# A change to a kernel

A Trainium2 kernel in raw Bass. Each change is traced through the code before it is run; then its result is given, and at the end why.

## The inputs

From the reference program:

~~~python
kernel_name = 'mk_macaron_d2_jaxref_r8_c2bab6'
~~~

The reference program's inputs, by name, type and shape:

~~~text
L0_attn_x: float32 [4, 1024, 128]
L0_attn_qkv_w: float32 [384, 128]
L0_attn_qkv_b: float32 [384]
L0_attn_proj_w: float32 [128, 128]
L0_attn_proj_b: float32 [128]
L0_ffn_W_r: float32 [128, 128]
L0_ffn_W_k: float32 [128, 128]
L0_ffn_W_v: float32 [128, 128]
L0_ffn_mu_r: float32 [128]
L0_ffn_mu_k: float32 [128]
L1_attn_Wq: float32 [128, 128]
L1_attn_bq: float32 [128]
L1_attn_Wk: float32 [128, 128]
L1_attn_bk: float32 [128]
L1_attn_Wv: float32 [128, 128]
L1_attn_bv: float32 [128]
L1_attn_Wo: float32 [128, 128]
L1_attn_bo: float32 [128]
L1_ffn_norm_scale: float32 [128]
L1_ffn_w_router: float32 [8, 128]
L1_ffn_w_up: float32 [8, 512, 128]
L1_ffn_w_down: float32 [8, 128, 256]
~~~

## The kernel

This version passes the check below. Parts that the changes do not touch are left out, as marked.

~~~python
from contextlib import ExitStack
from itertools import chain
import numpy as np
import concourse.bass as bass
from concourse import mybir
F32 = mybir.dt.float32
BF16 = mybir.dt.bfloat16
I32 = mybir.dt.int32
U32 = mybir.dt.uint32
ALU = mybir.AluOpType
ACT_FN = mybir.ActivationFunctionType
AX_X = mybir.AxisListType.X
P = 128
BATCH, SEQ, DIM = 4, 1024, 128
TOKENS = BATCH * SEQ
TILES = TOKENS // P
TPB = SEQ // P
BANK = 512
TPG = BANK // P
GROUPS = TILES // TPG
HEADS, HD = 16, 8
EXPERTS, TOPK, HIDDEN = 8, 2, 256
LN_EPS, RMS_EPS = 1e-5, 1e-6
SLOT_TILES = TOKENS * TOPK // P + EXPERTS - 1
SLOTS = SLOT_TILES * P
EXPERT_COLS = 2 * HIDDEN + HIDDEN // P * DIM
Q_PARTS = (0, 0, 1, 1, 0, 2)
K_PARTS = (0, 1, 0, 1, 2, 0)
QK_ROWS = len(Q_PARTS) * HD
MAX_ROWS = 2
MAX_SCORE = 60.0
STACK = 64
PAIRS = HEADS // 2
HEADS_PER_GROUP = 4
class Step:
    def __init__(self, issue):
        self.issue, self.raises = issue, []
    def then_inc(self, sem, by):
        self.raises.append((sem, by))
class Queue:
    def __init__(self):
        self.steps, self.registers = [], {}
    def put(self, issue):
        self.steps.append(Step(issue))
        return self.steps[-1]
    def issue_all(self, engine):
        for step in self.steps:
            instruction = step.issue(engine)
            for sem, by in step.raises:
                instruction.then_inc(sem, by)
    def only_if(self, flag, body):
        def issue(engine):
            with engine.If(engine.value_load(flag, min_val=0, max_val=1) != 0):
                body.issue_all(engine)
        self.put(issue)
    def wait_ge(self, *a):
        return self.put(lambda e: e.wait_ge(*a))
    def dma_start(self, *a, **k):
        return self.put(lambda e: e.dma_start(*a, **k))
    def indirect_dma_start(self, *a, **k):
        return self.put(lambda e: e.indirect_dma_start(*a, **k))
    def matmul(self, *a, **k):
        return self.put(lambda e: e.matmul(*a, **k))
    def load_offset(self, key, offset):
        def issue(e):
            self.registers[key] = e.value_load(offset, min_val=0, max_val=(EXPERTS - 1) * EXPERT_COLS)
        self.put(issue)
    def matmul_by_expert(self, out, stationary, moving, width, key, start=True, stop=True):
        return self.put(lambda e: e.matmul(out, stationary, moving[:, bass.ds(self.registers[key], width)],
                                           start=start, stop=stop))
    def transpose(self, *a, **k):
        return self.put(lambda e: e.transpose(*a, **k))
    def activation(self, *a, **k):
        return self.put(lambda e: e.activation(*a, **k))
    def memset(self, *a, **k):
        return self.put(lambda e: e.memset(*a, **k))
    def tensor_copy(self, *a, **k):
        return self.put(lambda e: e.tensor_copy(*a, **k))
    def tensor_scalar(self, *a, **k):
        return self.put(lambda e: e.tensor_scalar(*a, **k))
    def tensor_tensor(self, *a, **k):
        return self.put(lambda e: e.tensor_tensor(*a, **k))
    def scalar_tensor_tensor(self, *a, **k):
        return self.put(lambda e: e.scalar_tensor_tensor(*a, **k))
    def tensor_tensor_scan(self, *a, **k):
        return self.put(lambda e: e.tensor_tensor_scan(*a, **k))
    def tensor_reduce(self, *a, **k):
        return self.put(lambda e: e.tensor_reduce(*a, **k))
    def reciprocal(self, *a, **k):
        return self.put(lambda e: e.reciprocal(*a, **k))
    def bn_stats(self, *a, **k):
        return self.put(lambda e: e.bn_stats(*a, **k))
    def bn_aggr(self, *a, **k):
        return self.put(lambda e: e.bn_aggr(*a, **k))
class Program:
    def __init__(self, nc):
        self.sbuf_tensor, self.psum_tensor = nc.sbuf_tensor, nc.psum_tensor
        self.semaphore, self.dram_tensor = nc.semaphore, nc.dram_tensor
        self.tensor, self.vector, self.scalar, self.gpsimd, self.sync = (Queue() for _ in range(5))
    def build(self, nc):
        with nc.Block() as block:
            block.tensor(self.tensor.issue_all)
            block.vector(self.vector.issue_all)
            block.scalar(self.scalar.issue_all)
            block.gpsimd(self.gpsimd.issue_all)
            block.sync(self.sync.issue_all)
class Signal:
    def __init__(self, nc, ctx, name):
        self.sem, self.count, self.name = ctx.enter_context(nc.semaphore(name)), 0, name
    def after(self, instruction, by=1):
        instruction.then_inc(self.sem, by)
        self.count += by
        return (self, self.count)
def wait(engine, *marks):
    for mark in marks:
        if mark is not None:
            engine.wait_ge(mark[0].sem, mark[1])
class Ring:
    def __init__(self, banks):
        self.banks, self.free, self.n = list(banks), [None] * len(banks), -1
    def take(self):
        self.n = (self.n + 1) % len(self.banks)
        return self.n, self.banks[self.n], self.free[self.n]
    def narrow(self, engine, other, banks):
        wait(engine, *self.free)
        wait(other, *self.free)
        self.banks, self.free, self.n = list(banks), [None] * len(banks), -1
class Stage:
    def __init__(self, core, name):
        self.core, self.nc, self.name, self.ctx = core, core.nc, name, ExitStack()
        ctx = core.ctx
        self.pe = Signal(self.nc, ctx, f"{name}_pe")
        self.dve = Signal(self.nc, ctx, f"{name}_dve")
        self.act = Signal(self.nc, ctx, f"{name}_act")
        self.pool = Signal(self.nc, ctx, f"{name}_pool")
        self.dmas = []
    def sbuf(self, name, shape, dtype=F32):
        return self.ctx.enter_context(self.nc.sbuf_tensor(f"{self.name}_{name}", shape, dtype))
    def dma_signal(self, name):
        s = Signal(self.nc, self.core.ctx, f"{self.name}_{name}")
        self.dmas.append(s)
        return s
    def close(self):
        for engine in self.core.engines:
            for s in (self.pe, self.dve, self.act, self.pool, *self.dmas):
                if s.count:
                    wait(engine, (s, s.count))
        self.ctx.close()
PRODUCT, LONG_PRODUCT, OTHER = "uses the tensor engine", "fills the time of two such pieces", "uses others only"
class Side:
    def __init__(self):
        self.work = []
        self.rest = 0
    def add(self, work, first=False):
        one = [work, next(work)]
        self.work.insert(0 if first else len(self.work), one)
        return one
    def piece(self, one):
        try:
            one[1] = next(one[0])
        except StopIteration:
            self.work.remove(one)
    def run(self):
        products = 0
        for one in self.work[:2]:
            kind = one[1]
            if kind != OTHER:
                products += 1
                if self.rest or products > 1:
                    continue
            self.piece(one)
            if kind == LONG_PRODUCT:
                self.rest = 2
        self.rest = max(0, self.rest - 1)
    def finish(self, one):
        while one in self.work:
            self.piece(one)
    def finish_all(self):
        while self.work:
            self.finish(self.work[0])
class Core:
    def __init__(self, nc, ctx):
        self.nc, self.ctx = nc, ctx
        self.engines = (nc.tensor, nc.vector, nc.scalar, nc.gpsimd, nc.sync)
    def sbuf(self, name, shape, dtype=F32):
        return self.ctx.enter_context(self.nc.sbuf_tensor(name, shape, dtype))
def take_statistics(core, st, group, ready):
    wait(core.nc.vector, ready)
    for t in range(group * TPG, (group + 1) * TPG):
        m = st.dve.after(core.nc.vector.bn_stats(out=core.stats[:, t, :], in_=core.x[:, t, :]))
    wait(core.nc.vector, m)
    for t in range(group * TPG, (group + 1) * TPG):
        st.dve.after(core.nc.vector.bn_aggr(out=core.moments[:, t, :], in_=core.stats[:, t, :]))
def norm_factors(core, st, with_rms=False):
    nc = core.nc
    V = nc.vector
    var, std, fix = (st.sbuf(f"ln_{k}", [P, TILES]) for k in ("var", "std", "fix"))
    st.rstd = st.sbuf("rstd", [P, TILES])
    def chained(instruction):
        m = st.dve.after(instruction)
        wait(V, m)
        return m
    def inverse_root(m, out):
        wait(nc.scalar, m)
        m = st.act.after(nc.scalar.activation(std[:, :], var[:, :], ACT_FN.Sqrt))
        wait(V, m)
        chained(V.reciprocal(out, std[:, :]))
        chained(V.tensor_tensor(fix[:, :], var[:, :], out, ALU.mult))
        chained(V.tensor_tensor(fix[:, :], fix[:, :], out, ALU.mult))
        chained(V.tensor_scalar(fix[:, :], fix[:, :], -0.5, 1.5, ALU.mult, ALU.add))
        return chained(V.tensor_tensor(out, out, fix[:, :], ALU.mult))
# ... lines 212 to 214 left out
        st.scale_rms = st.sbuf("rms_scale", [P, TILES])
# ... lines 216 to 220 left out
def normalised(core, st, group, out, factors_ready, free=None):
    V = core.nc.vector
    wait(V, factors_ready, free)
    for i in range(TPG):
        t = group * TPG + i
        m = st.dve.after(V.tensor_scalar(out[:, i, :], core.x[:, t, :], core.moments[:, t, 0:1], st.rstd[:, t:t + 1],
                                         ALU.subtract, ALU.mult))
    return m
def to_channels(core, st, ring, source, ready, out, engine):
    nc = core.nc
    slot, bank, free = ring.take()
    wait(nc.tensor, free, ready)
    for i in range(TPG):
        m = nc.tensor.transpose(core.ps[:, bank, i * P:(i + 1) * P], source[:, i, :], core.ident[:, :])
# ... lines 235 to 242 left out
def channel_mix(core, name, w, mu_r, mu_k):
    nc = core.nc
    T, V, A, G = nc.tensor, nc.vector, nc.scalar, nc.gpsimd
    st = Stage(core, name)
    ring = Ring(range(8))
    m_factors = norm_factors(core, st)
    xt = st.sbuf("xt", [P, BATCH, 1 + SEQ])
    m_zero = st.pool.after(G.memset(xt[:, :, 0:1], 0.0))
    rest = st.sbuf("rest", [P, 2])
# ... lines 252 to 259 left out
    NB = 2
# ... lines 261 to 265 left out
        slot, bank, free = ring.take()
# ... lines 267 to 279 left out
    def normalise(g):
        if g < GROUPS:
            m_xn[g] = normalised(core, st, g, xn[:, g % NB, :, :], m_factors, m_xn_read.get(g - NB))
    def turn(g):
        if g < GROUPS:
            b, at = g // 2, (g % 2) * BANK
            m_xn_read[g], m_xt[g] = to_channels(core, st, ring, xn[:, g % NB, :, :], m_xn[g],
                                                xt[:, b, 1 + at:1 + at + BANK], "act")
# ... lines 288 to 290 left out
    for g in range(GROUPS):
        b, at = g // 2, (g % 2) * BANK
        turn(g + 1)
        slot, bank, free = ring.take()
# ... lines 295 to 301 left out
        slot, bank, free = ring.take()
        wait(T, free)
        for i in range(TPG):
            o = core.ps[:, bank, i * P:(i + 1) * P]
            T.matmul(o, xt[:, b, 1 + at + i * P:1 + at + (i + 1) * P], mixed[:, 0, :], start=True, stop=False)
            m = T.matmul(o, xt[:, b, at + i * P:at + (i + 1) * P], mixed[:, 1, :], start=False, stop=True)
        m = st.pe.after(m)
        wait(A, m, m_value_free.get(g - NB))
# ... lines 310 to 319 left out
def project_group(core, st, ring, heads_out, ready, group, weights, bias_rows, scratch, scratch_free):
    nc = core.nc
    T, V = nc.tensor, nc.vector
    slot, bank, free = ring.take()
# ... lines 324 to 328 left out
    m = ring.free[slot] = st.dve.after(V.tensor_copy(scratch, core.ps[:, bank, :]))
    yield PRODUCT
    slot, bank, free = ring.take()
    wait(T, free, m)
    for i in range(TPG):
        m = T.matmul(core.ps[:, bank, i * P:(i + 1) * P], scratch[:, i * P:(i + 1) * P], weights, start=True, stop=True)
    m_scratch = m = st.pe.after(m)
    xg = core.x[:, group * TPG:(group + 1) * TPG, :]
# ... lines 337 to 340 left out
    m_added = st.pool.after(nc.gpsimd.tensor_tensor(xg, xg, bias_rows[:, None, :].broadcast_to([P, TPG, DIM]), ALU.add))
    return m_read, m_scratch, m_added
def load_stacks(core, signal, parts, qk, stack):
    for s in range(2):
        for row, part in enumerate(K_PARTS if qk else Q_PARTS):
            src = parts[qk, part].rearrange("(r s d) t -> s d r t", s=2, d=HD)[s]
            rows = slice(s * STACK + row * HD, s * STACK + (row + 1) * HD)
            m = signal.after(core.nc.sync.dma_start(stack[rows, s, :, :] if qk else stack[rows, :, :], src), 16)
    return m
def softmax_attention(core, w, dram):
    nc = core.nc
    T, V, A, G, S = nc.tensor, nc.vector, nc.scalar, nc.gpsimd, nc.sync
    st = Stage(core, "attn")
    VW = HD + 1
    HALVES = SEQ // BANK
    LAG, NP = 2, 3
    HEAD_GROUPS = HEADS // HEADS_PER_GROUP
    SCORE_BANKS, PV_BANK, AUX_BANKS = ((0, 1), (2, 3), (4, 5)), 6, (7,)
    qs = st.sbuf("q_stack", [P, 2, PAIRS, SEQ], BF16)
    ks = st.sbuf("k_stack", [P, 2, 2, PAIRS, SEQ], BF16)
    v = st.sbuf("v", [P, 2, TPB, HEADS, VW])
    probs = st.sbuf("probs", [P, NP, HEADS_PER_GROUP * BANK])
    xn = st.sbuf("xn", [P, TPG, DIM])
    xt = st.sbuf("xt", [P, SEQ])
    t_cos, t_sin = (st.sbuf(k, [P, BANK]) for k in ("t_cos", "t_sin"))
    roped, square = (st.sbuf(k, [P, 2, BANK]) for k in ("roped", "square"))
    parts = st.sbuf("parts", [P, 2, 3, BANK], BF16)
    k_norms = st.sbuf("k_norms", [P, HALVES])
    k_top, k_of = st.sbuf("k_top", [P, 1]), st.sbuf("k_of", [P, HEADS])
    q_norm = st.sbuf("q_norm", [P, TPB, HEADS])
    upper, lower, width, neg_max = (st.sbuf(k, [P, HEADS, TPB]) for k in ("upper", "lower", "width", "neg_max"))
    lowest = st.sbuf("lowest", [P, 1])
    wide = st.sbuf("wide", [P, BATCH], I32)
    half_max = st.sbuf("half_max", [P, HEADS, TPB, HALVES])
    max_parts = st.sbuf("max_parts", [P, 2, P], BF16)
# ... lines 376 to 383 left out
    m_factors = norm_factors(core, st)
    wait(V, core.m_rope)
    def blank_stacks(buffer):
        ones = float(np.frombuffer(np.array([0x3F80, 0x3F80], np.uint16).tobytes(), np.float32)[0])
        def fill(rows, stacks, value):
            m = st.pool.after(G.memset(stacks[rows].rearrange("p r t -> p (r t)").bitcast(F32), value))
            wait(G, m)
            return m
        fill(slice(0, P), qs[:, buffer, :, :], 0.0)
        for s in range(2):
            fill(slice((1 - s) * STACK, (2 - s) * STACK), ks[:, buffer, s, :, :], 0.0)
            m = fill(slice(s * STACK + 32, (s + 1) * STACK), ks[:, buffer, s, :, :], ones)
        return m
    m_blank = {0: blank_stacks(0)}
    ring = Ring(range(8))
    own_head = core.own_block[:, :].rearrange("p (h c) -> p h c", c=HD + 1)[:, :, 0]
    m_stack_free, m_v_free = [None, None], [None, None]
    m_stack, m_v, m_max, m_xt = {}, {}, {}, {}
    m_xn_read, m_xt_read, m_squared, m_parts_stored = {}, None, [None, None], [None, None]
    m_norms = None
    def rows_in(b):
        for half in range(HALVES):
            g = HALVES * b + half
            m = normalised(core, st, g, xn[:, :, :], m_factors, m_xn_read.get(g - 1))
            yield PRODUCT
            wait(V, m_xt_read)
            m_xn_read[g], m_xt[b, half] = to_channels(core, st, ring, xn[:, :, :], m,
                                                      xt[:, half * BANK:(half + 1) * BANK], "dve")
    def project(b):
        turns = [(qk, half) for qk in range(2) for half in range(HALVES)]
        m_rotated, m_square = {}, {}
        def rotate(i):
            nonlocal m_xt_read
            qk, half = turns[i]
            cols = slice(half * BANK, (half + 1) * BANK)
            for which in range(2):
                yield LONG_PRODUCT
                slot, bank, free = ring.take()
                wait(T, free, m_xt[b, half])
                m = m_xt_read = st.pe.after(T.matmul(core.ps[:, bank, :], w["qk"][:, 2 * qk + which, :], xt[:, cols],
                                                     start=True, stop=True))
                wait(V, m, m_rotated.get(i - 1))
                table, dst = ((core.cos, t_cos), (core.sin, t_sin))[which]
                m = ring.free[slot] = st.dve.after(V.scalar_tensor_tensor(
                    dst[:, :], core.ps[:, bank, :], w["qk_bias"][:, 2 * qk + which:2 * qk + which + 1],
                    table[:, cols], ALU.add, ALU.mult))
            wait(G, m)
            m_rotated[i] = st.pool.after(G.tensor_tensor(roped[:, i % 2, :], t_cos[:, :], t_sin[:, :], ALU.add))
        def split(i):
            qk, half = turns[i]
            cols = slice(half * BANK, (half + 1) * BANK)
            k = i % 2
            wait(V, m_rotated[i], m_squared[k])
            m = m_square[i] = st.dve.after(V.tensor_tensor(square[:, k, :], roped[:, k, :], roped[:, k, :], ALU.mult))
            wait(V, m, m_parts_stored[k])
            for part in range(3):
                m = st.dve.after(V.tensor_copy(parts[:, k, part, :], roped[:, k, :]))
                wait(V, m)
                if part < 2:
                    m = st.dve.after(V.tensor_tensor(roped[:, k, :], roped[:, k, :], parts[:, k, part, :], ALU.subtract))
                    wait(V, m)
            wait(S, m, m_stack.get(b - 2))
            m_parts_stored[k] = parts_dma[k].after(
                S.dma_start(dram["parts"][b % 2, qk, :, :, cols].rearrange("k p t -> p k t"), parts[:, k, :, :]), 16)
        def norms(i):
            nonlocal m_norms
            qk, half = turns[i]
            k = i % 2
            slot, bank, free = ring.take()
            wait(T, free, m_square[i])
            if qk:
                m = m_squared[k] = st.pe.after(T.matmul(core.ps[:, bank, :], core.same_head[:, :], square[:, k, :],
                                                        start=True, stop=True))
                wait(V, m, m_norms)
                m_norms = ring.free[slot] = st.dve.after(V.tensor_reduce(k_norms[:, half:half + 1],
                                                                        core.ps[:, bank, :], AX_X, ALU.max))
                return
            for j in range(TPG):
                m = T.matmul(core.ps[:, bank, j * HEADS:(j + 1) * HEADS], square[:, k, j * P:(j + 1) * P], own_head,
                             start=True, stop=True)
            m = m_squared[k] = st.pe.after(m)
            wait(V, m)
            m_norms = ring.free[slot] = st.dve.after(V.tensor_copy(
                q_norm[:, half * TPG:(half + 1) * TPG, :].rearrange("p t h -> p (t h)"),
                core.ps[:, bank, 0:TPG * HEADS]))
        yield from rotate(0)
        for i in range(len(turns)):
            if i + 1 < len(turns):
                yield from rotate(i + 1)
            yield OTHER
            split(i)
            yield LONG_PRODUCT if turns[i][0] else PRODUCT
            norms(i)
            if i % HALVES == HALVES - 1:
                fill_stacks(b, turns[i][0])
    def values(b):
        nonlocal m_xt_read
        wait(V, m_v_one)
        for half in range(HALVES):
            yield LONG_PRODUCT
            slot, bank, free = ring.take()
            wait(T, free, m_xt[b, half])
            for i in range(TPG):
                at = half * BANK + i * P
                m = T.matmul(core.ps[:, bank, i * P:(i + 1) * P], xt[:, at:at + P], w["v"], start=True, stop=True)
            m_xt_read = m = st.pe.after(m)
            wait(V, m, m_v_free[b % 2])
            m_v[b] = ring.free[slot] = st.dve.after(V.tensor_tensor(
                v[:, b % 2, half * TPG:(half + 1) * TPG, :, 0:HD],
                core.ps[:, bank, :].rearrange("p (t h d) -> p t h d", t=TPG, h=HEADS),
                w["v_bias"].rearrange("p (h d) -> p h d", h=HEADS)[:, None, :, :].broadcast_to([P, TPG, HEADS, HD]),
                ALU.add))
    def fill_stacks(b, qk):
        wait(S, *m_parts_stored, m_stack_free[b % 2], m_blank[b % 2])
        m_stack[b] = load_stacks(core, stack_dma[b % 2], dram["parts"][b % 2], qk,
                                 (ks[:, b % 2, :, :, :] if qk else qs[:, b % 2, :, :]))
    def true_maxima(b):
        pe, dve = Signal(nc, core.ctx, f"max_pe{b}"), Signal(nc, core.ctx, f"max_dve{b}")
        products, reductions = Queue(), Queue()
        turns = [(pair, qt, s, half) for pair in range(PAIRS) for qt in range(TPB) for s in range(2)
                 for half in range(HALVES)]
        m_reduced = {}
        for i, (pair, qt, s, half) in enumerate(turns):
            rows = slice(s * STACK, s * STACK + QK_ROWS)
            bank = AUX_BANKS[i % len(AUX_BANKS)]
            wait(products, m_reduced.get(i - len(AUX_BANKS)))
            m = pe.after(products.matmul(core.ps[:, bank, :], qs[rows, b % 2, pair, qt * P:(qt + 1) * P],
                                         ks[rows, b % 2, s, pair, half * BANK:(half + 1) * BANK], start=True, stop=True))
            wait(reductions, m)
            m_reduced[i] = dve.after(reductions.tensor_reduce(half_max[:, 2 * pair + s, qt, half:half + 1],
                                                              core.ps[:, bank, :], AX_X, ALU.max))
        wait(reductions, m_reduced[len(turns) - 1])
        m = dve.after(reductions.tensor_reduce(
            neg_max[:, :, :].rearrange("p h q -> p (h q)"), half_max[:, :, :, :].rearrange("p h q k -> p (h q) k"),
            AX_X, ALU.max, negate=True))
        wait(products, m)
        return products, reductions
    def chained(instruction):
        m = st.dve.after(instruction)
        wait(V, m)
        return m
    def shifts(b):
        SAMPLE = BANK // (HEADS_PER_GROUP * TPB)
        yield PRODUCT
        wait(V, m_norms)
        chained(V.tensor_reduce(k_top[:, :], k_norms[:, :], AX_X, ALU.max))
        m = chained(V.tensor_scalar(k_of[:, :], own_head, k_top[:, 0:1], 1.0 / HD, ALU.mult, ALU.mult))
        slot, bank, free = ring.take()
        wait(T, free, m)
        m = st.pe.after(T.matmul(core.ps[:, bank, 0:HEADS], core.ones_f[:, :], k_of[:, :], start=True, stop=True))
        wait(V, m)
        ring.free[slot] = chained(V.tensor_tensor(
# ... lines 536 to 538 left out
        for s, first in ((s, first) for s in range(2) for first in range(0, PAIRS, HEADS_PER_GROUP)):
            yield PRODUCT
            slot, bank, free = ring.take()
            wait(T, free, m_stack[b])
# ... lines 543 to 561 left out
        slot, bank, free = ring.take()
# ... lines 563 to 567 left out
        products, reductions = true_maxima(b)
# ... lines 569 to 571 left out
        slot, bank, free = ring.take()
        m = st.pe.after(T.transpose(core.ps[:, bank, 0:P], neg_max[:, :, :].rearrange("p h q -> p (h q)"),
                                    core.ident[:, :]))
        wait(V, m, (max_store, max_store.count) if max_store.count else None)
        chained(V.tensor_copy(max_parts[:, 0, :], core.ps[:, bank, 0:P]))
        m = ring.free[slot] = st.dve.after(V.tensor_tensor(max_parts[:, 1, :], core.ps[:, bank, 0:P],
# ... lines 578 to 581 left out
        for s in range(2):
            first = s * STACK + QK_ROWS
            src = dram["maxima"][b].rearrange("k (r s j) q -> s k r (j q)", s=2, j=TPB)[s]
            m_max[b] = max_load.after(S.dma_start(qs[first:first + MAX_ROWS, b % 2, :, :], src), 16)
    def prepare(b, pause):
        yield from rows_in(b)
        yield from project(b)
        yield from values(b)
        for _ in range(pause):
            yield OTHER
        yield from shifts(b)
# ... lines 593 to 596 left out
    def scores_and_exp(n, b, group, half, kt):
        if kt == group == half == 0:
            wait(T, m_max[b])
        for e in range(2):
            k = (2 * n + e) % len(SCORE_BANKS)
            pair = 2 * group + e
            wait(T, slot_free[k])
            for s in range(2):
                m = T.matmul(core.ps[:, SCORE_BANKS[k][s], :], ks[:, b % 2, s, pair, kt * P:(kt + 1) * P],
                             qs[:, b % 2, pair, half * BANK:(half + 1) * BANK], start=True, stop=True)
            m = m_stack_free[b % 2] = st.pe.after(m)
            wait(A, m, m_pv.get(n - NP) if e == 0 else None)
            slot_free[k] = st.act.after(A.activation(
                probs[:, n % NP, 2 * e * BANK:2 * (e + 1) * BANK],
                core.ps[:, SCORE_BANKS[k][0]:SCORE_BANKS[k][1] + 1, :].rearrange("p a n -> p (a n)"), ACT_FN.Exp,
                scale=HD ** -0.5))
        m_exp[n] = slot_free[k]
    def weighted_sums(n, b, group, half, kt):
        wait(T, m_exp[n], *((m_v[b], pv_free[0]) if kt == 0 else ()))
        for j in range(HEADS_PER_GROUP):
            m = T.matmul(core.ps[32 * j:32 * j + VW, PV_BANK, :], v[:, b % 2, kt, HEADS_PER_GROUP * group + j, :],
                         probs[:, n % NP, j * BANK:(j + 1) * BANK], start=kt == 0, stop=kt == TPB - 1)
        m_pv[n] = m_v_free[b % 2] = st.pe.after(m)
        if kt == TPB - 1:
            side.add(divide(m_pv[n], b, group, half), first=True)
    def divide(m, b, group, half):
        k = (HALVES * group + half) % 2
        wait(V, m, m_sums_read[k])
        m = pv_free[0] = st.dve.after(V.tensor_copy(sums[:, k, :], core.ps[:, PV_BANK, :]))
        yield PRODUCT
        slot, bank, free = ring.take()
        wait(T, m, free)
# ... lines 629 to 633 left out
        m = st.dve.after(V.reciprocal(inv[:, k, :, :], got[:, :, :, HD]))
        wait(V, m, m_heads_read[half] if group == 0 else None)
        out = heads_out[:, half, :, group * 32:(group + 1) * 32].rearrange("p t (j d) -> p t j d", d=HD)
        m = ring.free[slot] = st.dve.after(V.tensor_tensor(
            out, got[:, :, :, 0:HD], inv[:, k, :, :, None].broadcast_to([P, TPG, HEADS_PER_GROUP, HD]), ALU.mult))
        if group == HEAD_GROUPS - 1:
            yield PRODUCT
            g = HALVES * b + half
            m_heads_read[half], m_scratch[0], m = yield from project_group(
                core, st, ring, heads_out[:, half, :, :], m, g, w["proj"], w["proj_bias"], scratch[:, :], m_scratch[0])
            yield OTHER
            yield OTHER
            take_statistics(core, st, g, m)
    for _ in prepare(0, 0):
        pass
    ring.narrow(T, V, AUX_BANKS)
    m_pv_zero = st.dve.after(V.memset(core.ps[:, PV_BANK, :], 0.0))
    wait(T, m_pv_zero)
    m_blank[1] = blank_stacks(1)
    side, ahead = Side(), None
    steps = [(b, group, half, kt) for b in range(BATCH) for group in range(HEAD_GROUPS) for half in range(HALVES)
             for kt in range(TPB)]
    for n in range(len(steps) + LAG):
        if n < len(steps):
            if steps[n][1:] == (0, 0, 0):
                side.finish(ahead)
                b = steps[n][0]
                ahead = side.add(prepare(b + 1, 10)) if b + 1 < BATCH else None
            scores_and_exp(n, *steps[n])
        if n >= LAG:
            weighted_sums(n - LAG, *steps[n - LAG])
        side.run()
    side.finish_all()
    st.close()
def experts(core, name, w, dram):
    nc = core.nc
    T, V, A, G, S = nc.tensor, nc.vector, nc.scalar, nc.gpsimd, nc.sync
    st = Stage(core, name)
    SCORE = 7
    ring = Ring(range(SCORE))
    m_factors = norm_factors(core, st, with_rms=True)
    xl, xr = st.sbuf("xl", [P, TILES, DIM]), st.sbuf("xr", [P, TILES, DIM])
    token_dma = st.dma_signal("token_store")
    rows = dram["tokens"].rearrange("(t p) c -> p t c", p=P)
    NX = 3
    xrt = st.sbuf("xrt", [P, NX, BANK])
    m_xl, m_xrt, m_score = {}, {}, {}
    def router(g):
        wait(T, m_xrt[g])
        for i in range(TPG):
            at = (g * TPG + i) * EXPERTS
            m = T.matmul(core.ps[:, SCORE, at:at + EXPERTS], xrt[:, g % NX, i * P:(i + 1) * P], w["router"],
                         start=True, stop=True)
        m_score[g] = st.pe.after(m)
    def normalise(g):
        if g < GROUPS:
            m_xl[g] = normalised(core, st, g, xl[:, g * TPG:(g + 1) * TPG, :], m_factors)
    normalise(0)
    normalise(1)
    for g in range(GROUPS):
        tiles = slice(g * TPG, (g + 1) * TPG)
        normalise(g + 2)
        wait(A, m_xl[g])
# ... lines 697 to 708 left out
    def wide(k, dtype=F32):
        return st.sbuf(k, N8, dtype)
    def bc(narrow):
        return narrow[:, :, None].broadcast_to(N8)
    def v_(instruction):
        m = st.dve.after(instruction)
        wait(V, m)
        return m
    score, key, scored2 = wide("score"), wide("key"), wide("scored2")
# ... lines 718 to 736 left out
    both = wide("both", BF16)
# ... lines 738 to 796 left out
    CHUNK = 16
# ... lines 798 to 803 left out
    CR, CT = [P, CHUNK, P], [P, CHUNK, SLOT_TILES]
    for k in range(TILES * TOPK // CHUNK):
# ... lines 806 to 815 left out
        m_weight = st.pool.after(G.tensor_tensor(tile_value[:, k % 2, :, 1, :], tile_hot[:, k % 2, :, :],
                                                 weight_c[:, :, None].broadcast_to(CT), ALU.mult))
        wait(T, m_row, m_weight, free_l if k == 0 else None)
        for i in range(CHUNK):
            n = k * CHUNK + i
# ... lines 821 to 839 left out
    NG, NB = 6, 3
# ... lines 841 to 847 left out
    XT, UP, HT, DOWN = (0, 1), (2, 3), (4, 5), (6, 7)
# ... lines 849 to 852 left out
    def gather(j):
        wait(G, m_xt.get(j - NG))
        m_g[j] = gather_dma[j % NG].after(G.indirect_dma_start(
            out=gathered[:, j % NG, :], out_offset=None, in_=dram["tokens"],
            in_offset=bass.IndirectOffsetOnAxis(ap=src_i[:, j:j + 1], axis=0)), 16)
    def turn(j):
        wait(T, m_g[j], m_gt.get(j - 2))
        m_xt[j] = st.pe.after(T.transpose(core.ps[:, XT[j % 2], 0:P], gathered[:, j % NG, :], core.ident[:, :]))
        wait(V, m_xt[j], m_up.get(j - NB))
        m_gt[j] = st.dve.after(V.tensor_copy(gt[:, j % NB, :], core.ps[:, XT[j % 2], 0:P]))
    def up(j):
        wait(T, m_gt[j], m_h.get(j - 2), m_silu.get(j - 2))
        bank = UP[j % 2]
        m_up[j] = st.pe.after(T.matmul_by_expert(core.ps[:, bank, :], gt[:, j % NB, :], w["all"], 2 * HIDDEN, j))
        wait(A, m_up[j], m_h.get(j - NB))
        m_silu[j] = st.act.after(A.activation(silu[:, j % NB, :], core.ps[:, bank, HIDDEN:2 * HIDDEN], ACT_FN.Silu))
        wait(V, m_silu[j], m_htp.get(j - NB))
        m_h[j] = st.dve.after(V.tensor_tensor(h[:, j % NB, :], core.ps[:, bank, 0:HIDDEN], silu[:, j % NB, :], ALU.mult))
    def turn_hidden(j):
        wait(T, m_h[j], m_ht.get(j - 2))
        bank = HT[j % 2]
        for k in range(2):
            m = T.transpose(core.ps[:, bank, k * P:(k + 1) * P], h[:, j % NB, k * P:(k + 1) * P], core.ident[:, :])
        m_htp[j] = st.pe.after(m)
        wait(A, m_htp[j], m_down.get(j - NB))
        m_ht[j] = st.act.after(A.activation(ht[:, j % NB, :], core.ps[:, bank, 0:HIDDEN], ACT_FN.Copy))
    def down(j):
        wait(T, m_ht[j], m_y.get(j - 2))
        bank = DOWN[j % 2]
        for k in range(2):
            m = T.matmul_by_expert(core.ps[:, bank, 0:DIM], ht[:, j % NB, k * P:(k + 1) * P],
                                   w["all"][:, 2 * HIDDEN + k * DIM:], DIM, j, start=k == 0, stop=k == 1)
        m_down[j] = st.pe.after(m)
        free = (scatter_dma[j % NG], scatter_dma[j % NG].count) if j >= NG else None
        wait(A, m_down[j], free)
        m_y[j] = st.act.after(A.activation(y[:, j % NG, :], core.ps[:, bank, 0:DIM], ACT_FN.Copy,
                                           scale=listed[:, 1, j:j + 1]))
    def scatter(j):
        wait(G, m_y[j])
        scatter_dma[j % NG].after(G.indirect_dma_start(
            out=dram["routed"], out_offset=bass.IndirectOffsetOnAxis(ap=dst_i[:, j:j + 1], axis=0),
            in_=y[:, j % NG, :], in_offset=None), 16)
    AHEAD = 4
# ... lines 896 to 920 left out
    NK = 4
# ... lines 922 to 936 left out
def linear_attention(core, w, dram):
    nc = core.nc
    T, V, A, G, S = nc.tensor, nc.vector, nc.scalar, nc.gpsimd, nc.sync
    st = Stage(core, "lin")
    VW, PAD = HD + 1, P // HEADS_PER_GROUP
    HEAD_GROUPS = HEADS // HEADS_PER_GROUP
    SCORE_BANKS, OUT_BANKS, AUX_BANKS = (0, 1, 2, 3), (4, 5), (6, 7)
    NQ, NS = 3, 5
# ... lines 945 to 950 left out
    xn, xt = st.sbuf("xn", [P, 2, TPG, DIM]), st.sbuf("xt", [P, 2, BANK])
    z, e, ln, rest = (st.sbuf(n, [P, 2, BANK]) for n in ("z", "e", "ln", "rest"))
    parts = st.sbuf("parts", [P, 2, 3, BANK], BF16)
    scores = st.sbuf("scores", [P, NS, BANK])
    state, update = st.sbuf("state", [P, 2, HEADS, VW]), st.sbuf("update", [P, 2, HEADS, VW])
# ... lines 956 to 962 left out
    def blank_stacks(n):
        G.memset(ks[:, n, :, :, :].rearrange("p s r t -> p (s r t)").bitcast(F32), 0.0)
        return st.pool.after(G.memset(qs[:, n, :, :].rearrange("p r t -> p (r t)").bitcast(F32), 0.0))
    m_blank = {0: blank_stacks(0)}
    for bank in OUT_BANKS:
# ... lines 968 to 977 left out
    m_xn_read, m_xt_read, m_rest_read, m_k_read, m_parts = {}, {}, {}, {}, {}
# ... lines 979 to 981 left out
    m_group_end = {}
    def prepare(g):
        n = g % NQ
        m = normalised(core, st, g, xn[:, g % 2, :, :], m_factors, m_xn_read.get(g - 2))
        yield PRODUCT
        wait(A, m_xt_read.get(g - 2))
        m_xn_read[g], m_xt = to_channels(core, st, ring, xn[:, g % 2, :, :], m, xt[:, g % 2, :], "act")
        yield PRODUCT
# ... lines 990 to 1003 left out
        slot, bank, free = ring.take()
# ... lines 1005 to 1008 left out
        m_xt_read[g] = m = st.pe.after(m)
# ... lines 1010 to 1015 left out
        engine, done = (G, V), (st.pool, st.dve)
# ... lines 1017 to 1026 left out
        for i in (1, 0):
            wait(engine[i], *m_rest[i])
            m = done[i].after(engine[i].tensor_tensor(rest[:, i, :], ln[:, i, :], rest[:, i, :], ALU.add))
            wait(V, m, m_group_end.get(g - NQ) if i == 0 else m_k_read.get(g - 2))
            m_value[i] = m_rest_read[g, i] = st.dve.after(V.scalar_tensor_tensor(
                dst[i], z[:, i, :], 0.0, rest[:, i, :], ALU.max, ALU.add))
            yield OTHER
        m_q[g] = m_value[0]
        def rounded(i, part):
            if part == 0:
                wait(A, (parts_dma[i], parts_dma[i].count) if parts_dma[i].count else None)
            wait(A, m_value[i])
            m_part[i] = st.act.after(A.activation(parts[:, i, part, :], rest[:, i, :] if part else dst[i], ACT_FN.Copy))
        def less(i, part):
            wait(engine[i], m_part[i], m_rest_read[g, i])
            m_value[i] = done[i].after(engine[i].tensor_tensor(
                rest[:, i, :], rest[:, i, :] if part else dst[i], parts[:, i, part, :], ALU.subtract))
        def stored(i):
            m_parts_made[g, i] = m_part[i]
            wait(S, m_part[i], m_stack.get(g - NQ))
            m_parts[g, i] = parts_dma[i].after(S.dma_start(dram["lin_parts"][n, i].rearrange("k p t -> p k t"),
                                                           parts[:, i, :, :]), 16)
# ... lines 1049 to 1053 left out
        slot, bank, free = ring.take()
# ... lines 1055 to 1076 left out
    def fill_stacks(g):
        wait(S, m_parts[g, 0], m_parts[g, 1], m_group_scored.get(g - NQ), m_blank[g % NQ])
        n = g % NQ
        for qk, stack in ((0, qs[:, n, :, :]), (1, ks[:, n, :, :, :])):
            m_stack[g] = load_stacks(core, stack_dma[n], dram["lin_parts"][n], qk, stack)
    m_masked, m_av, m_inter, m_state = {}, {}, {}, {}
    score_free, out_free = [None] * len(SCORE_BANKS), [None] * 2
    def own_scores(n, g, c, gr):
        bank = SCORE_BANKS[n % len(SCORE_BANKS)]
        wait(T, score_free[n % len(SCORE_BANKS)], m_stack[g] if c == gr == 0 else None)
        by_act = n % 2
        tokens = slice(c * P, (c + 1) * P)
# ... lines 1089 to 1097 left out
        engine = A if by_act else V
        wait(engine, m, m_av.get(n - NS))
        if by_act:
            m = st.act.after(A.activation(scores[:, n % NS, :], core.ps[:, bank, :], ACT_FN.Relu))
# ... lines 1102 to 1107 left out
    def weighted_sums(n, g, c, gr):
        u = g * TPG + c
        out = core.ps[:, OUT_BANKS[u % 2], gr * P:(gr + 1) * P]
        first = u % TPB == 0
        wait(T, out_free[u % 2] if gr == 0 else None, None if first else m_state[u], m_q[g])
        if not first:
            for j in range(HEADS_PER_GROUP):
                m = T.matmul(out[PAD * j:PAD * j + VW, :], state[:, u % 2, gr * HEADS_PER_GROUP + j, :],
                             q[:, g % NQ, c * P:(c + 1) * P], start=True, stop=False)
            m_inter[u] = st.pe.after(m)
        wait(T, m_masked[n], m_v[g])
        for j in range(HEADS_PER_GROUP):
            m = T.matmul(out[PAD * j:PAD * j + VW, :], v[:, g % NQ, c, gr * HEADS_PER_GROUP + j, :],
                         scores[:, n % NS, j * P:(j + 1) * P], start=first, stop=True)
        m_av[n] = m_group_end[g] = st.pe.after(m)
# ... lines 1123 to 1126 left out
        slot, bank, free = ring.take()
# ... lines 1128 to 1141 left out
    def finish(u, n):
        g, c = divmod(u, TPG)
        wait(V, m_av[n], m_sums_read.get(u - 2))
        m = out_free[u % 2] = st.dve.after(V.tensor_copy(sums[:, u % 2, :], core.ps[:, OUT_BANKS[u % 2], :]))
        yield PRODUCT
        slot, bank, free = ring.take()
        wait(T, m, free)
        for i in range(HEAD_GROUPS):
            mm = T.transpose(core.ps[:, bank, i * P:(i + 1) * P], sums[:, u % 2, i * P:(i + 1) * P], core.ident[:, :])
        m = m_sums_read[u] = st.pe.after(mm)
        got = core.ps[:, bank, :].rearrange("p (h c) -> p h c", c=PAD)
        wait(V, m)
        m = st.dve.after(V.reciprocal(inv[:, u % 2, :], got[:, :, HD]))
        wait(V, m, m_heads_read.get(g - 2))
        m = ring.free[slot] = st.dve.after(V.tensor_tensor(
            heads_out[:, g % 2, c, :].rearrange("p (h d) -> p h d", h=HEADS), got[:, :, 0:HD],
            inv[:, u % 2, :, None].broadcast_to([P, HEADS, HD]), ALU.mult))
        if c == TPG - 1:
            yield PRODUCT
            marks = yield from project_group(core, st, ring, heads_out[:, g % 2, :, :], m, g, w["qkvo"][:, 3, :],
                                             w["o_bias"], scratch[:, :], m_scratch[0])
            m_heads_read[g], m_scratch[0], m_added[g] = marks
            yield OTHER
            yield OTHER
            take_statistics(core, st, g, m_added[g])
# ... lines 1167 to 1176 left out
    LAG, START = 3, 1
    side, ahead = Side(), None
# ... lines 1179 to 1195 left out
def macaron_kernel(bass_nc, t, stages=6, first=0):
    nc = Program(bass_nc)
    with ExitStack() as ctx:
        core = Core(nc, ctx)
        S, V, G = nc.sync, nc.vector, nc.gpsimd
        core.x = core.sbuf("x", [P, TILES, DIM])
        core.ps = ctx.enter_context(nc.psum_tensor("ps", [P, 8, BANK], F32))
        load = Stage(core, "load")
        done = load.dma_signal("in")
        def loaded(name, shape, dtype=F32):
            buf = core.sbuf("c_" + name, shape, dtype)
            done.after(nc.scalar.dma_start(buf[:], t[name]), 16)
            return buf
# ... lines 1209 to 1213 left out
        core.ident = loaded("ident", [P, P])
        mix_w = loaded("mix_w", [P, 3, DIM])
        mus = loaded("mus", [P, 2])
        core.causal = loaded("causal", [P, P])
        core.own_block = loaded("own_block", [P, HEADS * (HD + 1)])
        core.head_in_4 = loaded("head_in_4", [P, HEADS_PER_GROUP])
        core.slot_tile = loaded("slot_tile", [P, SLOT_TILES])
        core.spare_row = loaded("spare_row", [P, SLOT_TILES])
        core.iota_p = loaded("iota_p", [P, P])
        core.lane1 = loaded("lane1", [P, 1])
        core.same_head = loaded("same_head", [P, P])
        core.rev_expert = loaded("rev_expert", [P, EXPERTS])
        core.number1 = loaded("number1", [P, TILES * TOPK])
# ... lines 1227 to 1236 left out
        core.before = core.sbuf("before_bf", [P, P], BF16)
        core.ones_bf = core.sbuf("ones_bf", [P, P], BF16)
        core.ones_f = core.sbuf("ones_f", [P, P])
        load.pool.after(G.memset(core.ones_f[:, :], 1.0))
        core.stats = core.sbuf("stats", [P, TILES, 6])
        core.moments = core.sbuf("moments", [P, TILES, 2])
        core.zeros = core.sbuf("zeros", [P, TILES * EXPERTS])
# ... lines 1244 to 1251 left out
        dram = {
            "parts": nc.dram_tensor("qk_parts", [2, 2, 3, P, SEQ], BF16, kind="Internal").ap(),
            "lin_parts": nc.dram_tensor("lin_qk_parts", [3, 2, 3, P, BANK], BF16, kind="Internal").ap(),
            "maxima": nc.dram_tensor("row_maxima", [BATCH, 2, P, P], BF16, kind="Internal").ap(),
            "tokens": nc.dram_tensor("tokens", [TOKENS, DIM], F32, kind="Internal").ap(),
            "routed": nc.dram_tensor("routed", [TOKENS * TOPK + SLOTS, DIM], F32, kind="Internal").ap(),
        }
        mix = [mix_w[:, i, :] for i in range(3)]
        with ExitStack() as rope_ctx:
            core.cos = rope_ctx.enter_context(nc.sbuf_tensor("cos", [P, SEQ], F32))
            core.sin = rope_ctx.enter_context(nc.sbuf_tensor("sin", [P, SEQ], F32))
# ... lines 1263 to 1273 left out
        with ExitStack() as late:
            expert_w = late.enter_context(nc.sbuf_tensor("expert_w", [P, EXPERTS, EXPERT_COLS], F32))
# ... lines 1276 to 1296 left out
def constants():
# ... lines 1298 to 1307 left out
    return {
        "cos": np.tile(cos.T, (HEADS, 1)).astype(f), "sin": np.tile((sin * sign).T, (HEADS, 1)).astype(f),
# ... lines 1310 to 1314 left out
        "slot_tile": np.tile(ar(SLOT_TILES, dtype=f), (P, 1)), "spare_row": spare.astype(f),
        "iota_p": np.tile(ar(P, dtype=f), (P, 1)), "lane1": ar(1, P + 1, dtype=f)[:, None],
        "number1": (ar(TILES * TOPK)[None, :] * P + ar(P)[:, None] + 1).astype(f),
        "same_head": (head[:, None] == head[None, :]).astype(f),
        "rev_expert": np.tile(ar(EXPERTS, 0, -1, dtype=f), (P, 1)),
    }
def layout(i):
# ... lines 1322 to 1324 left out
    a = {k: np.asarray(v) for k, v in i.items()}
    def cols(*ws):
        return c(np.stack([w.T for w in ws], axis=1))
    def rows(*bs):
        return c(np.broadcast_to(np.stack(bs)[None], (P, len(bs), DIM)))
# ... lines 1330 to 1344 left out
def kernel(**inputs):
    import concourse.bacc as _bacc
    from concourse.bass_utils import run_bass_kernel_spmd as _run
    nc = _bacc.Bacc("TRN2", target_bir_lowering=False, num_devices=1)
    arrays = {**layout(inputs), **constants()}
    t = {n: nc.dram_tensor("in_" + n, a.shape, mybir.dt.from_np(a.dtype), kind="ExternalInput").ap()
         for n, a in arrays.items()}
    t["out"] = nc.dram_tensor("out_0", (TOKENS, DIM), F32, kind="ExternalOutput").ap()
    macaron_kernel(nc, t)
    r = _run(nc, [{"in_" + n: a for n, a in arrays.items()}], core_ids=[0])
    return r.results[0]["out_0"].reshape(BATCH, SEQ, DIM)
~~~

## The check

Each version is built for the chip and then run in the instruction-level simulator with its race detector on. The run must end, and the outputs must be finite and agree with the reference within bounds. A version can fail by a data race, a semaphore race, a deadlock, NaN or inf, wrong values, a read of memory that it has not written, or a refusal by the build. The simulator fills memory that was never written with NaN and refuses most reads of bytes that still belong to an earlier tile. The race detector takes semaphore waits and drains, with what follows from them, as order. Queue order serves between TensorE's matmuls and transposes, except in the row-tile case below; on another engine it does not order a compute instruction's write after an earlier compute instruction's read, whatever the distance. It also counts as data races, when nothing orders them, two engines on one PSUM bank and 32-partition quadrant, reads included; two matmuls from different row tiles of one tiling mode into one bank and quadrant; and two Pool instructions in which different Q7 cores both read or both write the same 16 partitions, the cores being counted from each operand's start partition. A wait on an engine's compute instruction covers its earlier compute instructions. Most reads of SBUF or PSUM bytes last written under another tensor's name are refused, padding included.

## Change 1, to the kernel above

~~~diff
--- before.py
+++ after.py
@@ -146,11 +146,10 @@
                 if s.count:
                     wait(engine, (s, s.count))
         self.ctx.close()
-PRODUCT, LONG_PRODUCT, OTHER = "uses the tensor engine", "fills the time of two such pieces", "uses others only"
+PRODUCT, SAME_BANK, OTHER = "uses the tensor engine", "goes on with the bank of its last piece", "uses others only"
 class Side:
     def __init__(self):
         self.work = []
-        self.rest = 0
     def add(self, work, first=False):
         one = [work, next(work)]
         self.work.insert(0 if first else len(self.work), one)
@@ -161,17 +160,14 @@
         except StopIteration:
             self.work.remove(one)
     def run(self):
+        works = sorted(self.work, key=lambda one: one[1] != SAME_BANK)[:2]
         products = 0
-        for one in self.work[:2]:
-            kind = one[1]
-            if kind != OTHER:
+        for one in works:
+            if one[1] != OTHER:
                 products += 1
-                if self.rest or products > 1:
+                if products > 1:
                     continue
             self.piece(one)
-            if kind == LONG_PRODUCT:
-                self.rest = 2
-        self.rest = max(0, self.rest - 1)
     def finish(self, one):
         while one in self.work:
             self.piece(one)
@@ -353,6 +349,7 @@
     st = Stage(core, "attn")
     VW = HD + 1
     HALVES = SEQ // BANK
+    PAUSE = 0
     LAG, NP = 2, 3
     HEAD_GROUPS = HEADS // HEADS_PER_GROUP
     SCORE_BANKS, PV_BANK, AUX_BANKS = ((0, 1), (2, 3), (4, 5)), 6, (7,)
@@ -396,6 +393,7 @@
         return m
     m_blank = {0: blank_stacks(0)}
     ring = Ring(range(8))
+    PIECES = (slice(0, BANK // 2), slice(BANK // 2, BANK))
     own_head = core.own_block[:, :].rearrange("p (h c) -> p h c", c=HD + 1)[:, :, 0]
     m_stack_free, m_v_free = [None, None], [None, None]
     m_stack, m_v, m_max, m_xt = {}, {}, {}, {}
@@ -417,11 +415,14 @@
             qk, half = turns[i]
             cols = slice(half * BANK, (half + 1) * BANK)
             for which in range(2):
-                yield LONG_PRODUCT
+                yield PRODUCT
                 slot, bank, free = ring.take()
                 wait(T, free, m_xt[b, half])
-                m = m_xt_read = st.pe.after(T.matmul(core.ps[:, bank, :], w["qk"][:, 2 * qk + which, :], xt[:, cols],
-                                                     start=True, stop=True))
+                for piece in PIECES:
+                    if piece.start:
+                        yield SAME_BANK
+                    m = m_xt_read = st.pe.after(T.matmul(core.ps[:, bank, piece], w["qk"][:, 2 * qk + which, :],
+                                                         xt[:, cols][:, piece], start=True, stop=True))
                 wait(V, m, m_rotated.get(i - 1))
                 table, dst = ((core.cos, t_cos), (core.sin, t_sin))[which]
                 m = ring.free[slot] = st.dve.after(V.scalar_tensor_tensor(
@@ -449,11 +450,15 @@
             nonlocal m_norms
             qk, half = turns[i]
             k = i % 2
+            yield PRODUCT
             slot, bank, free = ring.take()
             wait(T, free, m_square[i])
             if qk:
-                m = m_squared[k] = st.pe.after(T.matmul(core.ps[:, bank, :], core.same_head[:, :], square[:, k, :],
-                                                        start=True, stop=True))
+                for piece in PIECES:
+                    if piece.start:
+                        yield SAME_BANK
+                    m = m_squared[k] = st.pe.after(T.matmul(core.ps[:, bank, piece], core.same_head[:, :],
+                                                            square[:, k, piece], start=True, stop=True))
                 wait(V, m, m_norms)
                 m_norms = ring.free[slot] = st.dve.after(V.tensor_reduce(k_norms[:, half:half + 1],
                                                                         core.ps[:, bank, :], AX_X, ALU.max))
@@ -472,18 +477,19 @@
                 yield from rotate(i + 1)
             yield OTHER
             split(i)
-            yield LONG_PRODUCT if turns[i][0] else PRODUCT
-            norms(i)
+            yield from norms(i)
             if i % HALVES == HALVES - 1:
                 fill_stacks(b, turns[i][0])
     def values(b):
         nonlocal m_xt_read
         wait(V, m_v_one)
         for half in range(HALVES):
-            yield LONG_PRODUCT
+            yield PRODUCT
             slot, bank, free = ring.take()
             wait(T, free, m_xt[b, half])
             for i in range(TPG):
+                if i == TPG // 2:
+                    yield SAME_BANK
                 at = half * BANK + i * P
                 m = T.matmul(core.ps[:, bank, i * P:(i + 1) * P], xt[:, at:at + P], w["v"], start=True, stop=True)
             m_xt_read = m = st.pe.after(m)
@@ -658,7 +664,7 @@
             if steps[n][1:] == (0, 0, 0):
                 side.finish(ahead)
                 b = steps[n][0]
-                ahead = side.add(prepare(b + 1, 10)) if b + 1 < BATCH else None
+                ahead = side.add(prepare(b + 1, PAUSE)) if b + 1 < BATCH else None
             scores_and_exp(n, *steps[n])
         if n >= LAG:
             weighted_sums(n - LAG, *steps[n - LAG])
~~~

### Trace

1. Hunks in order.
- Constants: `LONG_PRODUCT` goes, `SAME_BANK` comes, and `Side.rest` goes.
- `Side.run`: sorts works so that one at `SAME_BANK` leads, takes two, and allows one tensor piece per run. `rest` is gone.
- `PAUSE = 0`, `PIECES` = columns 0:256 and 256:512.
- `rotate`: one 512-column matmul becomes two of 256 into one ring bank, with a yield between. Touches `xt`, `m_xt_read`, `st.pe`.
- `norms`: becomes a generator with its own `yield PRODUCT`. The qk=1 matmul is split the same way. Touches `square`, `m_squared`, `k_norms`.
- `project`: `yield from norms(i)`.
- `values`: yields after two of its four matmuls.
- The main loop passes `PAUSE` for 10.

2. Can another work take bank 7 while a generator stands at `SAME_BANK`? After `ring.narrow(T, V, AUX_BANKS)` the ring has one slot. `take()` returns `free[0]`, and `ring.free[slot]` is updated only after the V read is issued. A take in the gap would get a stale mark and overwrite the first half.
- Trip A: work = [divide at PRODUCT, ahead at PRODUCT]. Divide runs; ahead counts `products` = 2 and is skipped.
- Trip B: divide at OTHER, ahead at PRODUCT. Divide's piece runs, then ahead takes bank 7, issues columns 0:256 and stops at `SAME_BANK`. In the next run the sort key False puts ahead first; a divide at PRODUCT would make 2 and be skipped. Ahead issues 256:512, the V read, and sets `ring.free[0]`.
- Trip C: ahead alone at SAME_BANK, then `weighted_sums` does `side.add(divide(...), first=True)`. The `next(work)` inside add runs only the V copy of bank 6, up to divide's first `yield PRODUCT`, with no take. The sort again puts ahead in front.
Within one run, ahead leading at PRODUCT and stopping at SAME_BANK leaves `products` = 1, so a second PRODUCT is barred by `if products > 1`.

3. Can an OTHER piece take a bank? The printed OTHER pieces are `split(i)`, which ends at the new `yield PRODUCT` at the head of `norms`, and divide's two OTHER pieces ending in `take_statistics`. After `norms`, `fill_stacks` queues DMAs and the next `rotate` yields PRODUCT before its take. `values` and `shifts` also yield PRODUCT before taking. With the pause at 0, `values` runs straight into the `yield PRODUCT` of `shifts`. No bank is taken from an OTHER piece.

4. Do `finish` and `finish_all` bypass the guard? `side.finish(ahead)` drives ahead itself, so a half-filled bank 7 is completed by its owner. A divide left behind stands between completed takes: its printed takes set `ring.free[slot]` before the next yield. `finish_all` starts with `self.work[0]`, but in batch 3 `ahead` is None and the earlier preparation was finished at that batch's first step, so only divides remain. Inside `project_group` and `shifts` some lines are left out; their printed takes complete within a piece.

5. Is the split PSUM write right? Both matmuls use `start=True, stop=True` on disjoint columns. The Trainium skill's PSUM page says that first_mm clears written bits over the whole bank but not data, so columns 0:256 survive the second matmul; nothing accumulates there. Both halves use the same full row tile. T waits `free` before piece one, so no V read of bank 7 is open. V waits the second mark on `st.pe`; matmuls complete in order (the tensor engine page), which covers the first half. `xt[:, cols][:, piece]` has 256 columns and `core.ps[:, bank, piece]` 256, so shapes agree; with half=1, piece=1 the columns are 768:1024.

6. `values`: the yield comes at i=2, after blocks 0 and 1. `m` after i=3 covers all four, and `m_xt_read` is set then. Could `xt` be overwritten in the gap? Only `rows_in` writes `xt`, and only one preparation is alive, because `finish(ahead)` precedes the next `add`. In `rotate`, `m_xt_read` ends at the second piece. Closed.

7. `norms` state over yields: for qk=1, i=2, k=0, `m_squared[0]` is first the mark of piece 0 and then of piece 1. The next reader of `m_squared[0]` is `split(0)` of the next batch, after piece 1. The bare `return` ends the generator, and the qk=0 path falls through to four matmuls and a copy. `square` is not rewritten in between since `split` follows in the same generator.

8. Do earlier pieces read marks too soon? `values(b+1)` waits `m_v_free[(b+1)%2]`, whose last user is the sums of batch b-1, issued two steps late, at steps 0 and 1 of batch b. Side pieces per run are at most one for ahead: `rows_in` takes 2, `rotate(0)` 4 and `rotate(1)` 4, plus more turns, so `values` starts well after step 1. `fill_stacks` uses `m_stack_free[(b+1)%2]`; all scores of b-1 were issued before the add. `dram["parts"]` writes wait `m_stack.get(b-2)`, unchanged.

9. Can a divide now be delayed until its marks are stale? `m_sums_read[k]` and `heads_out` reuse come 16 steps later, scratch reuse 8 steps later. Divide stands first in `work` and yields only to one SAME_BANK piece, after which ahead is at PRODUCT and divide wins, or at OTHER and both run. A last-group divide has a handful of pieces, with at most about one lost run after each, so its scratch mark is set in time.

10. Deadlock? Each wait in the changed code names a mark already issued, such as `m`, `free`, `m_norms` or `m_rotated.get(i - 1)`, so queue order stays acyclic. Increments on `st.pe` all come from TensorE in order, so no semaphore race appears. `t_cos` rewrites still wait the G add of the previous turn; at a batch's first turn V has already waited `m_rotated[3]` in `split(3)`.

11. Names: `self.rest` and `LONG_PRODUCT` have no remaining printed use after the diff. `linear_attention` shares `Side`; its printed yields are PRODUCT and OTHER, for which sorting is stable and the one-product rule is unchanged. Its unprinted lines are not judged.

12. Weighing: no fault found. The riskiest access is the second half-bank matmul into bank 7 after a yield; it is closed by `sorted(self.work, key=lambda one: one[1] != SAME_BANK)` together with `if products > 1`. The forecast is that the check passes.

Verdict before the run: it passes the check (chance of passing: 92 in 100).

### Result

The version passed the check.

## Why change 1 passed

A near version failed with a data race:

~~~text
PsumBankConflict: PSUM bank conflict (core 0): DVE READ(ps) and the earlier PE WRITE(ps) both use PSUM bank 7, partitions 0-31, and nothing orders them: the earlier instruction is PE instruction #419 and engine DVE is only synchronized with PE instructions through #410.
Prior Instruction I-1159 :  PE Matmult out=[dt.float32@ps_set+3840:[[4096, 128], [1, 256]]] in=[dt.float32@attn_xt_set+768:[[1024, 128], [1, 256]], dt.float32@c_qk_w_set+128:[[512, 128], [1, 128]]] start_tensor_calc=True stop_tensor_calc=True tile_size=(128, 128) tile_position=(0, 0)  update:S[attn_pe]++1
[cut]
~~~

From that version to this one:

~~~diff
--- before.py
+++ after.py
@@ -147,9 +147,8 @@
                     wait(engine, (s, s.count))
         self.ctx.close()
-PRODUCT, LONG_PRODUCT, OTHER = "uses the tensor engine", "fills the time of two such pieces", "uses others only"
+PRODUCT, SAME_BANK, OTHER = "uses the tensor engine", "goes on with the bank of its last piece", "uses others only"
 class Side:
     def __init__(self):
         self.work = []
-        self.rest = 0
     def add(self, work, first=False):
         one = [work, next(work)]
@@ -162,15 +161,12 @@
             self.work.remove(one)
     def run(self):
+        works = sorted(self.work, key=lambda one: one[1] != SAME_BANK)[:2]
         products = 0
-        for one in self.work[:2]:
-            kind = one[1]
-            if kind != OTHER:
+        for one in works:
+            if one[1] != OTHER:
                 products += 1
-                if self.rest or products > 1:
+                if products > 1:
                     continue
             self.piece(one)
-            if kind == LONG_PRODUCT:
-                self.rest = 2
-        self.rest = max(0, self.rest - 1)
     def finish(self, one):
         while one in self.work:
@@ -425,5 +421,5 @@
                 for piece in PIECES:
                     if piece.start:
-                        yield PRODUCT
+                        yield SAME_BANK
                     m = m_xt_read = st.pe.after(T.matmul(core.ps[:, bank, piece], w["qk"][:, 2 * qk + which, :],
                                                          xt[:, cols][:, piece], start=True, stop=True))
@@ -461,5 +457,5 @@
                 for piece in PIECES:
                     if piece.start:
-                        yield PRODUCT
+                        yield SAME_BANK
                     m = m_squared[k] = st.pe.after(T.matmul(core.ps[:, bank, piece], core.same_head[:, :],
                                                             square[:, k, piece], start=True, stop=True))
@@ -494,5 +490,5 @@
             for i in range(TPG):
                 if i == TPG // 2:
-                    yield PRODUCT
+                    yield SAME_BANK
                 at = half * BANK + i * P
                 m = T.matmul(core.ps[:, bank, i * P:(i + 1) * P], xt[:, at:at + P], w["v"], start=True, stop=True)
~~~

The weak place is the pause in `rotate`, `norms` and `values` between two writes into bank 7. After `ring.narrow(T, V, AUX_BANKS)` the ring has one bank, and `ring.free[slot]` is renewed only after the second write. A `ring.take()` by a divide in the gap would get the same bank with an old mark. `sorted(self.work, key=lambda one: one[1] != SAME_BANK)[:2]` puts the half-done work first, even ahead of a divide added with `first=True`. It then counts as the one product, so `if products > 1` bars the divide's tensor piece.

The near version pauses with `yield PRODUCT` and walks `self.work[:2]` in order, so a divide at the front can go first. In the message, `ps_set+3840` is bank 7 plus 256 columns, `attn_xt_set+768` is half 1, second piece, and `c_qk_w_set+128` is the second matrix: the second piece of `rotate`, q side. It waits for nothing of its own. The DVE read, ordered only through PE #410 against write #419, is likely a divide's read of the same bank; the message does not name its instruction. The PSUM page and the checker both require order between two engines on one bank and quadrant.

On a chip. No chip run of this version is shown, and a pass in the simulator leaves that open.

The trace in hindsight. The forecast was right. Step 2 decided it, by following a divide at PRODUCT, at OTHER and newly added against a half-filled bank 7. The column range 768:1024 of step 5 agrees with the message's `attn_xt_set+768`. Steps 3 and 4 rested partly on left-out lines of `shifts`, `divide` and `project_group`, and step 9's count of lost runs was an estimate. The pass settles those doubts for the checker, including the removed pause of 10 and the removed `rest`. Step 2 could have said that the sort stands before `[:2]`, which also covers two divides ahead of the preparation.

To carry over. When a generator that holds a ring bank gains a yield before it renews `ring.free`, check every scheduler path, including work inserted at the front, for another `ring.take()` that can be issued in the gap.
